# A change to a kernel

A Trainium2 kernel in raw Bass. Each change is traced through the code before it is run; then its result is given, and at the end why.

## The inputs

From the reference program:

~~~python
kernel_name = 'mk_conv_seq_d4_conv_nhwc256_r4_f5834a'
~~~

The reference program's inputs, by name, type and shape:

~~~text
x: float32 [32, 56, 56, 64]
L1_conv_w1: float32 [1, 1, 64, 128]
L1_conv_b1: float32 [128]
L1_conv_g1: float32 [128]
L1_conv_be1: float32 [128]
L1_conv_m1: float32 [128]
L1_conv_v1: float32 [128]
L1_conv_w2: float32 [3, 3, 4, 128]
L1_conv_b2: float32 [128]
L1_conv_g2: float32 [128]
L1_conv_be2: float32 [128]
L1_conv_m2: float32 [128]
L1_conv_v2: float32 [128]
L1_conv_w3: float32 [1, 1, 128, 64]
L1_conv_b3: float32 [64]
L2_conv_mask_matrix: float32 [64, 64, 64]
L2_conv_norm1_w: float32 [64]
L2_conv_norm1_b: float32 [64]
L2_conv_qkv_w: float32 [192, 64]
L2_conv_qkv_b: float32 [192]
L2_conv_rpb_table: float32 [225, 8]
L2_conv_proj_w: float32 [64, 64]
L2_conv_proj_b: float32 [64]
L2_conv_norm2_w: float32 [64]
L2_conv_norm2_b: float32 [64]
L2_conv_fc1_w: float32 [256, 64]
L2_conv_fc1_b: float32 [256]
L2_conv_fc2_w: float32 [64, 256]
L2_conv_fc2_b: float32 [64]
L3_conv_ln1_g: float32 [64]
L3_conv_ln1_b: float32 [64]
L3_conv_dw_w: float32 [3, 3, 1, 64]
L3_conv_dw_b: float32 [64]
L3_conv_dwln_g: float32 [64]
L3_conv_dwln_b: float32 [64]
L3_conv_off_w: float32 [64, 288]
L3_conv_off_b: float32 [288]
L3_conv_mask_w: float32 [64, 144]
L3_conv_mask_b: float32 [144]
L3_conv_inproj_w: float32 [64, 64]
L3_conv_inproj_b: float32 [64]
L3_conv_outproj_w: float32 [64, 64]
L3_conv_outproj_b: float32 [64]
L3_conv_ln2_g: float32 [64]
L3_conv_ln2_b: float32 [64]
L3_conv_fc1_w: float32 [64, 256]
L3_conv_fc1_b: float32 [256]
L3_conv_fc2_w: float32 [256, 64]
L3_conv_fc2_b: float32 [64]
~~~

## The kernel

This version passes the check below. Parts that the changes do not touch are left out, as marked.

~~~python
from contextlib import ExitStack
import numpy as np
import concourse.bass as bass
from concourse import mybir
F32 = mybir.dt.float32
BF16 = mybir.dt.bfloat16
ALU = mybir.AluOpType
ACT = mybir.ActivationFunctionType
AX = mybir.AxisListType
B, HW, C = 32, 56, 64
T = HW * HW
ROWS = 8
CH = HW // ROWS
N = ROWS * HW
# ... lines 15 to 18 left out
NW = HW // WIN
HEADS, HD = 8, 8
G, KP = 16, 9
UNITS = G * KP
PAIRS = UNITS // 2
OBLK = UNITS * 2 // 32
FBLK = -(-UNITS // 32)
# ... lines 26 to 31 left out
PAD = HW + 2
BASE = 1
XR = 68
# ... lines 35 to 51 left out
def build(nc, x, consts, coords, selb, out):
    with ExitStack() as ctx:
        def sb(name, shape, dt=F32):
            return ctx.enter_context(nc.sbuf_tensor(name, shape, dt))
        psum = ctx.enter_context(nc.psum_tensor("psum", [128, 8, 512], F32))
        sems = {}
        def S(name):
            if name not in sems:
                sems[name] = ctx.enter_context(nc.semaphore("s_" + name))
            return sems[name]
        K = sb("consts_sb", [128, NCOL])
        SELB = sb("selb_sb", [128, 8 * 3 * 128], BF16)
        def k(name, rows=128, lo=0, n=None, row0=0):
            at, size = COL[name]
            return K[row0:row0 + rows, at + lo:at + (size if n is None else lo + n)]
        ident = k("ident")
        xN = sb("xN", [TP, TILES, C])
# ... lines 69 to 93 stand in the diff
        work = sb("work", [128, 16 * N])
        area = [0]
        def take(n, rows=128):
            area[0] += n
            return work[0:rows, area[0] - n:area[0]]
# ... lines 99 to 104 stand in the diff
        area[0] = 0
# ... lines 106 to 118 stand in the diff
        O3 = sb("O3", [128, OBLK, N], BF16)
        orng = sb("orng", [TP, 2 * TPC])
# ... lines 121 to 127 left out
        def bank(b, rows=128, n=N, row0=0, at=0):
            return psum[row0:row0 + rows, b, at:at + n]
        def pair_of(b):
            return psum[:, b:b + 2, 0:N]
        def winview(ap, order):
            if order == "window":
                return ap.rearrange("p (w r c) -> p w r c", w=NW, r=ROWS)
            return ap.rearrange("p (r w c) -> p w r c", w=NW, r=ROWS)
# ... lines 136 to 143 left out
        def wait_apart(eng, sem, value):
            if id(eng) not in held:
                held[id(eng)] = eng.alloc_register("awaited")
            eng.reg_add(held[id(eng)], value - 1, 1)
            eng.wait_ge(S("consts"), 32)
            eng.wait_ge(sem, held[id(eng)])
        block = ctx.enter_context(nc.Block())
# ... lines 151 to 167 stand in the diff
            pe.sem_inc(S("y3_ps"), BASE)
            mm = nc.tensor.matmul
            def ln(name, src, c1):
# ... lines 171 to 180 stand in the diff
            pe.wait_ge(S("consts"), 32)
            passes = pe.alloc_register("passes_pe")
            pe.reg_mov(passes, 0)
            with pe.Fori(0, B) as i:
                pe.wait_ge(S("xN"), 16 * i + 16)
                wait_apart(pe, S("oN"), BASE + i * CH)
                for t in range(CH):
                    if t >= 2:
                        wait_apart(pe, S("xT"), i * CH + t - 1)
                    for u in range(TPC):
                        tile = t * TPC + u
                        nc.tensor.transpose(bank(1 + t % 2, C, TP, 0, TP * u), xN[:, tile, :], k("ident", TP, 0, TP)) \
# ... lines 193 to 197 left out
                nc.tensor.transpose(bank(3, C, C), g64[:, 128:192], k("ident", C, 0, C)).then_inc(S("attnT_ps"), 1)
                wait_apart(pe, S("attnT"), i + 1)
                wait_apart(pe, S("xT"), i * CH + CH)
                with pe.Fori(0, CH) as t:
                    c = i * CH + t
                    pe.wait_ge(S("h1"), BASE + c)
                    mm(bank(0), attnT[:], xT[:, bass.ds(t * N, N)], start=True, stop=True).then_inc(S("y0_ps"), 1)
# ... lines 205 to 238 stand in the diff
                            wait_apart(pe, S("prob"), c * NW + (w + 1))
# ... lines 240 to 245 left out
                        if e < NW:
                            w = e
                            ws = slice(64 * w, 64 * w + 64)
                            wait_apart(pe, S("kexp"), c * NW + (w + 1))
# ... lines 250 to 271 left out
                        if e >= 2:
                            w = e - 2
                            pe.wait_ge(S("o"), c * NW + (w + 1))
                            m = mm(bank(2, 64, 64, 0, 64 * w), oS2[:, w % 2, :], k("idft"), start=(w == 0),
                                   stop=(w == NW - 1), skip_group_check=True)
# ... lines 277 to 309 stand in the diff
                    m.then_inc(S("logits_ps"), 1)
                    for b in range(OBLK):
                        if b >= 4:
                            pe.wait_ge(S("orest"), c * OBLK + b - 3)
                        m = mm(bank(b % 4, 96), k("off", XR, 96 * b, 96), x1c[:], start=True, stop=True)
                        m.then_inc(S("off_ps"), 1)
# ... lines 316 to 319 left out
                    for f in range(FBLK):
                        pe.wait_ge(S("mX"), c1)
                        if f >= 2:
                            wait_apart(pe, S("maskE"), c * FBLK + f - 1)
                        for u in range(TPC):
                            m = nc.tensor.transpose(bank(4 + f % 2, 128, TP, 0, TP * u),
                                                    mX[:, u, 128 * f:128 * f + 128], k("ident", TP, 0, TP))
                        m.then_inc(S("mask_ps"), 1)
                    pe.wait_ge(S("osplit"), c * OBLK + OBLK)
                    pe.wait_ge(S("maskE"), c * FBLK + FBLK)
                    wait_apart(pe, S("npass"), c1)
                    todo = pe.value_load(npass[0:1, 0:1], min_val=1, max_val=PASSES)
                    with pe.Fori(0, todo) as h:
                        n = pe.snap(passes, min_val=0, max_val=PASSES * B * CH)
                        for P in range(PAIRS + 4):
                            if P < PAIRS:
                                pe.wait_ge(S("abs"), n * PAIRS + (P + BASE))
                                gs, ob, f = pair(P)
                                for kind in range(3):
                                    lo = ((P % 8) * 3 + kind) * 128
                                    m = mm(bank(kind), SELB[:, lo:lo + 128], O3[:, ob, :], start=True, stop=True)
                                m.then_inc(S("spread"), 1)
                            if P >= 4:
# ... lines 343 to 345 left out
                                if R % PPB == 0 and f >= 1:
                                    pe.wait_ge(S("T2"), n * FBLK + f)
# ... lines 348 to 355 left out
                            if 2 <= P < PAIRS + 2:
                                Q = P - 2
                                gs, ob, f = pair(Q)
                                if Q == 0:
                                    pe.wait_ge(S("imgW"), n + 1)
                                pe.wait_ge(S("hat"), n * PAIRS + Q + 1)
# ... lines 362 to 369 stand in the diff
                            m = mm(bank(0, C), k("outw", 128, 64 * f, 64), T2[:, f, :], start=(f == 0),
                                   stop=(f == FBLK - 1))
# ... lines 372 to 378 stand in the diff
                        m = nc.tensor.transpose(bank(0, TP, C, 0, C * u), y4c[:, TP * u:TP * u + TP], k("ident", C, 0, C))
                    m.then_inc(S("oN_ps"), 1)
        @block.scalar
        def _(act):
            act.sem_inc(S("abs"), BASE)
            act.sem_inc(S("h1"), BASE)
            fn = nc.scalar.activation
            cells = iter(range(16))
            def set_for(func):
                cell = next(cells)
                fn(probe[:, cell:cell + 1], k("eps2", 1), func)
            def ln(name, eps, c1):
                act.wait_ge(S(name + "_cen"), c1)
                fn(sq[:], bank(0, C), ACT.Square).then_inc(S(name + "_sq"), 1)
                set_for(ACT.Ln)
                act.wait_ge(S(name + "_var"), c1)
                fn(std[:], bank(1, C), ACT.Ln, bias=k(eps, C)).then_inc(S(name + "_ln"), 1)
                act.wait_ge(S(name + "_ln"), c1)
                fn(rstd[:], std[:], ACT.Exp, scale=-0.5).then_inc(S(name + "_r"), 1)
            def gelu(name, b1, c1):
                set_for(ACT.Gelu)
                act.wait_ge(S(name + "_h"), c1)
# ... lines 401 to 406 stand in the diff
            act.wait_ge(S("bn"), 4)
            passes = act.alloc_register("passes_act")
            act.reg_mov(passes, 0)
            with act.Fori(0, B) as i:
                for t in range(CH):
                    act.wait_ge(S("xT_ps"), i * TILES + TPC * (t + 1))
                    fn(xT[:, t * N:t * N + N], bank(1 + t % 2, C), ACT.Copy).then_inc(S("xT"), 1)
# ... lines 414 to 416 left out
                with act.Fori(0, CH) as t:
                    c = i * CH + t
                    act.wait_ge(S("y0_ps"), c + 1)
                    fn(y0T[:, bass.ds(t * N, N)], bank(0, C), ACT.Copy).then_inc(S("y0"), 1)
# ... lines 421 to 436 stand in the diff
                            act.wait_ge(S("probT_ps"), c * NW + (w + 1))
                            if w >= 2:
                                act.wait_ge(S("o_ps"), c * NW + (w - 1))
                            fn(pT[w % 2], bank((6, 1)[w % 2], 128, 512), ACT.Copy).then_inc(S("probT"), 1)
                        if e < NW:
                            w = e
                            act.wait_ge(S("shifted"), c * NW + (w + 1))
                            if w >= 2:
# ... lines 445 to 462 stand in the diff
                            act.wait_ge(S("off_ps"), c * OBLK + b + 1)
                            if b >= 2:
                                act.wait_ge(S("orest"), c * OBLK + b - 1)
                            fn(O3[0:32, b, :], bank(b % 4, 32), ACT.Copy)
                            fn(ohi[:, b % 2, :], bank(b % 4, 96), ACT.Copy).then_inc(S("ohi"), 1)
                        if b == 1:
                            act.wait_ge(S("mshift"), c1)
                            fn(eN, lg, ACT.Exp).then_inc(S("mexp"), 1)
                        if b >= 1:
                            act.wait_ge(S("orest"), c * OBLK + b)
                            if b >= 3:
                                act.wait_ge(S("osplit"), c * OBLK + b - 2)
                            fn(omid[:, (b - 1) % 2, :], orest[:, (b - 1) % 2, :], ACT.Copy).then_inc(S("omid"), 1)
                    for f in range(FBLK):
                        act.wait_ge(S("mask_ps"), c * FBLK + f + 1)
                        fn(maskE[:, f, :], bank(4 + f % 2), ACT.Copy).then_inc(S("maskE"), 1)
                    wait_apart(act, S("npass"), c1)
                    todo = act.value_load(npass[0:1, 0:1], min_val=1, max_val=PASSES)
                    with act.Fori(0, todo) as h:
                        n = act.snap(passes, min_val=0, max_val=PASSES * B * CH)
                        act.wait_ge(S("imgW"), n + 1)
                        for P in range(PAIRS):
                            act.wait_ge(S("spread"), n * PAIRS + P + 1)
                            if P >= 2:
                                act.wait_ge(S("hat"), n * PAIRS + P - 1)
# ... lines 488 to 495 stand in the diff
            dve.sem_inc(S("oN"), BASE)
            dve.sem_inc(S("y3"), BASE)
            v = nc.vector
            def ln(name, gamma, c1):
# ... lines 500 to 505 stand in the diff
                dve.wait_ge(S("bnsd"), j + 1)
                v.reciprocal(bnp[:, 6 + j:7 + j], bnp[:, 4 + j:5 + j]).then_inc(S("bnt"), 1)
                v.tensor_tensor(bnp[:, 8:9], b_, m_, ALU.subtract).then_inc(S("bnt"), 1)
                dve.wait_ge(S("bnt"), 2 * j + 2)
                v.tensor_tensor(bnp[:, 2 * j:2 * j + 1], bnp[:, 6 + j:7 + j], g_, ALU.mult).then_inc(S("bn"), 1)
                dve.wait_ge(S("bn"), 2 * j + 1)
                v.scalar_tensor_tensor(bnp[:, 2 * j + 1:2 * j + 2], bnp[:, 8:9], bnp[:, 2 * j:2 * j + 1], be_,
                                       ALU.mult, ALU.add).then_inc(S("bn"), 1)
# ... lines 514 to 520 stand in the diff
                dve.wait_ge(S("gram"), BASE + i + 1)
                v.tensor_reduce(g64[:, 192:193], bank(0, C, C), AX.X, ALU.max).then_inc(S("gmx"), 1)
                dve.wait_ge(S("gmx"), i + 1)
                v.tensor_scalar(g64[:, 193:194], g64[:, 192:193], -C ** -0.5, None, ALU.mult).then_inc(S("gmax"), 1)
# ... lines 525 to 527 left out
                v.scalar_tensor_tensor(g64[:, 128:192], g64[:, 0:64], g64[:, 195:196], k("ident", C, 0, C),
# ... lines 529 to 550 stand in the diff
                            w = e - 2
# ... lines 552 to 555 left out
                            v.tensor_tensor(by_head(oS), by_head(bank(7, 128, 64)),
                                            bc(st[:, w % 3, 5, :].rearrange("p (h o) -> p h o", o=1), (128, 8, 8)),
                                            ALU.mult).then_inc(S("on"), 1)
# ... lines 559 to 586 left out
                        if 1 <= e <= NW:
                            w = e - 1
                            dve.wait_ge(S("prob"), c * NW + (w + 1))
                            v.tensor_reduce(st[:, w % 3, 3, :], by_head(pS[w % 2]), AX.X, ALU.add).then_inc(S("ssum"), 1)
                            dve.wait_ge(S("ssum"), c * NW + (w + 1))
                            v.scalar_tensor_tensor(st[:, w % 3, 4, :], st[:, w % 3, 1, :], k("zeros2"),
                                                   st[:, w % 3, 3, :], ALU.mult, ALU.add).then_inc(S("ssum2"), 1)
# ... lines 594 to 596 left out
                    v.tensor_copy(winview(oT, "raster"), winview(bank(2, 64), "window")).then_inc(S("oT"), 1)
# ... lines 598 to 612 stand in the diff
                    for half in (0, 64):
                        for at in (LEAD, LEAD + 64):
# ... lines 615 to 624 stand in the diff
                    spread9 = lambda a: bc(mst[:, a, :].rearrange("p (t g o) -> p t g o", t=TPC, o=1), (TP, TPC, G, KP))
# ... lines 626 to 628 left out
                    v.tensor_tensor(by_group(lg), logits, spread9(0), ALU.subtract).then_inc(S("mshift"), 1)
# ... lines 630 to 633 left out
                    v.tensor_scalar(orng[:, TPC:], orng[:, TPC:], -1.0, None, ALU.mult).then_inc(S("orneg"), 1)
                    dve.wait_ge(S("orneg"), c1)
                    v.tensor_reduce(omost[:], orng[:], AX.X, ALU.max).then_inc(S("omost"), 1)
                    for b in range(OBLK + 1):
# ... lines 638 to 655 left out
                        if b == 2:
# ... lines 657 to 662 left out
                            v.tensor_tensor(by_group(mN), by_group(eN), spread9(2), ALU.mult).then_inc(S("mN"), 1)
# ... lines 664 to 666 left out
                            for f in range(FBLK):
                                ks = min(8, (UNITS - 32 * f) // 4)
                                for q in range(4):
                                    dst = mX[:, :, 128 * f + 32 * q:128 * f + 32 * q + 4 * ks] \
                                        .rearrange("p t (k c) -> p t k c", c=4)
                                    src = mN[:, :, 32 * f:32 * f + 4 * ks] \
# ... lines 673 to 678 stand in the diff
                    todo = dve.value_load(npass[0:1, 0:1], min_val=1, max_val=PASSES)
                    with dve.Fori(0, todo) as h:
                        n = dve.snap(passes, min_val=0, max_val=PASSES * B * CH)
                        for P in range(PAIRS + 4):
                            if 2 <= P < PAIRS + 2:
                                Q = P - 2
                                dve.wait_ge(S("sumx"), n * PAIRS + Q + 1)
                                if Q >= 2:
                                    dve.wait_ge(S("sumyd"), n * PAIRS + Q - 1)
                                v.tensor_tensor(prod[:, Q % 2], pair_of(3 + 2 * (Q % 2)), hY[:, Q % 2], ALU.mult) \
                                    .then_inc(S("prod"), 1)
                            if P < PAIRS:
# ... lines 691 to 697 stand in the diff
                                f = last_pair.index(P - 4)
                                dve.wait_ge(S("sumyd"), n * PAIRS + last_pair[f] + 1)
                                v.tensor_tensor(T2[:, f, :], bank(7), maskE[:, f, :], ALU.mult) \
                                    .then_inc(S("T2"), 1)
                        dve.wait_ge(S("y3_ps"), BASE + n + 1)
                        dve.wait_ge(S("y3i"), c1)
                        dve.wait_ge(S("y3"), BASE + n)
                        v.tensor_tensor(y3c[:], bank(0, C), y3c[:], ALU.add).then_inc(S("y3"), 1)
                        dve.reg_add(passes, passes, 1)
# ... lines 707 to 712 stand in the diff
                    dve.wait_ge(S("oN_ps"), c1)
                    dve.wait_ge(S("stored"), BASE * 16 + 16 * c)
                    v.tensor_copy(oN[:].rearrange("p t c -> p (t c)"), bank(0, TP, TPC * C)).then_inc(S("oN"), 1)
        @block.gpsimd
        def _(pool):
            pool.sem_inc(S("xinP"), BASE)
            g = nc.gpsimd
            g.memset(h1p[:], 0.0).then_inc(S("cleared"), 1)
# ... lines 721 to 728 stand in the diff
            with pool.Fori(0, B) as i:
# ... lines 730 to 736 stand in the diff
                        g.tensor_tensor(kexp[w % 2].rearrange("p (h m) -> p h m", h=HEADS),
                                        bc(kS[:, 64 * w:64 * w + 64].rearrange("p (o m) -> p o m", o=1), (128, 8, 64)),
# ... lines 739 to 748 stand in the diff
                    wait_apart(pool, S("npass"), c1)
                    todo = pool.value_load(npass[0:1, 0:1], min_val=1, max_val=PASSES)
                    with pool.Fori(0, todo) as h:
                        n = pool.snap(passes, min_val=0, max_val=PASSES * B * CH)
                        wait_apart(pool, S("img"), BASE + i * CH + CH)
                        wait_apart(pool, S("y3_ps"), BASE + n)
                        g.tensor_copy(ycol[:], K[:, bass.ds(COL["yneg"][0] + t + h * (WROWS // 8), 1)])
                        g.tensor_copy(imgW[:], imgF[:, :, bass.ds(t * ROWS + h * WROWS, WROWS)]).then_inc(S("imgW"), 1)
                        pool.reg_add(passes, passes, 1)
def kernel(**inp):
# ... lines 759 to 773 left out
    w2 = np.zeros((128, 9, 128), f)
# ... lines 775 to 815 left out
    dw = np.zeros((64, 9, 128), f)
# ... lines 817 to 843 left out
    for n, e in EPS.items():
        put(n, np.full((128, 1), e, f))
    p = np.arange(128)
    sy = np.zeros((128, 60), f)
    sy[p, 28 + p // WROWS] = 1
# ... lines 849 to 855 stand in the diff
        sel[0:3, 4 * j + 2, j, 0, 64:128] = 1
        sel[0:3, 4 * j + 1, j, 1] = 1
        sel[0:3, 4 * j + 3, j, 2] = 1
    sel = sel.reshape(128, -1).astype(ml_dtypes.bfloat16)
# ... lines 860 to 867 left out
~~~

## The check

Each version is built for the chip and then run in the instruction-level simulator with its race detector on. The run must end, and the outputs must be finite and agree with the reference within bounds. A version can fail by a data race, a semaphore race, a deadlock, NaN or inf, wrong values, a read of memory that it has not written, or a refusal by the build. The simulator fills memory that was never written with NaN and refuses most reads of bytes that still belong to an earlier tile.

## Change 1, to the kernel above

~~~diff
--- before.py
+++ after.py
@@ -69,25 +69,23 @@
         shared = sb("shared", [128, T])
         xT = shared[0:C, :]
         T2 = shared[:, 0:FBLK * N].rearrange("p (f n) -> p f n", f=FBLK)
-        y0T = sb("y0T", [C, T])
+        y0T = sb("y0T", [C, T + N])
         y2T = y0T
-        h1p = sb("h1p", [128, PAD, PAD])
-        xinP = sb("xinP", [C, PAD, PAD])
+        h1p = sb("h1p", [128, PAD + ROWS, PAD])
+        xinP = sb("xinP", [C, PAD + ROWS, PAD])
         imgF = sb("imgF", [128, C, CYC])
         imgW = sb("imgW", [128, C, WROWS])
         bnp = sb("bnp", [128, 9])
         g64 = sb("g64", [C, 3 * 64 + 4])
         attnT = sb("attnT", [C, 2 * C])
-        h2c = sb("h2c", [128, N])
         y1c = sb("y1c", [C, N])
         y2a = sb("y2a", [C, N])
-        y2c = sb("y2c", [C, N])
         y3c = y2a
-        y4c = sb("y4c", [C, N])
         sq = sb("sq", [C, N])
         rstd = sb("rstd", [C, N])
         std = sb("std", [C, N])
         xn = sb("xn", [C, N])
+        y4c = std
         probe = sb("probe", [1, 16])
         ln_out = sb("ln_out", [C, N])
         dwc = y1c
@@ -99,6 +97,8 @@
         XS, xwN, qS, kS = take(N), take(N, 64), take(N), take(N)
         sS = take(512)
         kexp, dS, pS, pT = ([take(512), take(512)] for _ in range(4))
+        h2c = kexp[0][:, 0:N]
+        sqN, stdN, rstdN, xnN, xin, y2c, y1t = (a[0:C, 0:N] for a in (sS, *dS, *pS, *pT))
         oT = take(N, C)
         vS = take(256).rearrange('p (b m) -> p b m', b=2)
         oS = take(64)
@@ -106,13 +106,14 @@
         lg, eN, mN = (take(TPC * UNITS, TP).rearrange("p (t u) -> p t u", t=TPC) for _ in range(3))
         orest = take(2 * N, 96).rearrange("p (b n) -> p b n", b=2)
         mX = take(TPC * FBLK * 128, TP).rearrange("p (t r) -> p t r", t=TPC)
+        sqB, stdB, rstdB, xnB = (take(N, C) for _ in range(4))
         area[0] = 0
-        aX, hX = (take(2 * N).rearrange("p (b n) -> p b n", b=2) for _ in range(2))
+        aX = take(2 * N).rearrange("p (b n) -> p b n", b=2)
         aY, hY, prod = (take(4 * N).rearrange("p (b s n) -> p b s n", b=2, s=2) for _ in range(3))
         st = sb("st", [128, 3, 6, 8])
         oS2 = sb("oS2", [128, 2, 64])
         gl = sb("gl", [128, 2, N])
-        xin = sb("xin", [C, N])
+        hX = [shared[:, FBLK * N:(FBLK + 2) * N].rearrange("p (s n) -> p s n", s=2), gl]
         x1c = sb("x1c", [XR, N])
         ohi = sb("ohi", [96, 2, N], BF16)
         omid = sb("omid", [96, 2, N], BF16)
@@ -151,17 +152,22 @@
         @block.sync
         def _(sp):
             sp.sem_inc(S("stored"), BASE * 16)
+            sp.sem_inc(S("coords"), BASE * 16)
             sp.dma_start(K[:], consts).then_inc(S("consts"), 16)
             sp.dma_start(SELB[:], selb).then_inc(S("consts"), 16)
             with sp.Fori(0, B) as i:
                 sp.wait_ge(S("gram"), BASE + i)
                 sp.dma_start(xN[:], x_dram[i]).then_inc(S("xN"), 16)
+                sp.wait_ge(S("coords"), BASE * 16 + 16 * (CH + 1) * i)
+                sp.dma_start(x1c[64:XR, :], coords[:, 0:N]).then_inc(S("coords"), 16)
                 with sp.Fori(0, CH) as t:
                     c = i * CH + t
-                    sp.dma_start(x1c[64:XR, :], coords[:, bass.ds(t * N, N)]).then_inc(S("coords"), 16)
+                    sp.wait_ge(S("off_ps"), OBLK * (c + 1))
+                    sp.dma_start(x1c[64:XR, :], coords[:, bass.ds((t + 1) * N, N)]).then_inc(S("coords"), 16)
                     sp.wait_ge(S("oN"), BASE + c + 1)
                     sp.dma_start(out_dram[i, :, bass.ds(t * TPC, TPC), :], oN[:]).then_inc(S("stored"), 16)
             sp.wait_ge(S("stored"), BASE * 16 + 16 * B * CH)
+            sp.wait_ge(S("coords"), BASE * 16 + 16 * B * (CH + 1))
         @block.tensor
         def _(pe):
             pe.sem_inc(S("gram"), BASE)
@@ -171,10 +177,54 @@
                 mm(bank(0, C), k("center", C), src, start=True, stop=True).then_inc(S(name + "_cen"), 1)
                 wait_apart(pe, S(name + "_sq"), c1)
                 mm(bank(1, C), k("mean", C), sq[:], start=True, stop=True).then_inc(S(name + "_var"), 1)
-            def mlp(name, src, w1, w2, c1):
+            def dwconv(t):
+                for tap in range(9):
+                    m = mm(bank(5), k("dw", C, 128 * tap, 128),
+                           xinP[:, bass.ds(t * ROWS + tap // 3, ROWS), tap % 3:tap % 3 + HW],
+                           start=(tap == 0), stop=(tap == 8))
+                m.then_inc(S("dw_ps"), 1)
+            def dwln(d1):
+                wait_apart(pe, S("dw"), d1)
+                mm(bank(6, C), k("center", C), dwc[:], start=True, stop=True).then_inc(S("dl_cen"), 1)
+                wait_apart(pe, S("dl_sq"), d1)
+                mm(bank(7, C), k("mean", C), sqB, start=True, stop=True).then_inc(S("dl_var"), 1)
+            def conv(t, taps):
+                for tap in taps:
+                    m = mm(bank(6), k("w2", 128, 128 * tap, 128),
+                           h1p[:, bass.ds(t * ROWS + tap // 3, ROWS), tap % 3:tap % 3 + HW],
+                           start=(tap == 0), stop=(tap == 8))
+                if 8 in taps:
+                    m.then_inc(S("h2_ps"), 1)
+            def conv3(d):
+                pe.wait_ge(S("h2"), d)
+                mm(bank(7, C), k("w3"), h2c, start=True, stop=True).then_inc(S("y1_ps"), 1)
+            def n1_center(d):
+                wait_apart(pe, S("y1"), d)
+                mm(bank(6, C), k("center", C), y1c[:], start=True, stop=True).then_inc(S("n1_cen"), 1)
+            def n1_square(d):
+                wait_apart(pe, S("n1_sq"), d)
+                mm(bank(7, C), k("mean", C), sqN, start=True, stop=True).then_inc(S("n1_var"), 1)
+            def turn(d):
+                wait_apart(pe, S("xs"), d)
+                for w in range(NW):
+                    m = nc.tensor.transpose(bank(6, 64, 64, 0, 64 * w), XS[0:64, 64 * w:64 * w + 64],
+                                            k("ident", 64, 0, 64))
+                m.then_inc(S("xw_ps"), 1)
+            def fourier(d):
+                wait_apart(pe, S("xw"), d)
+                for w in range(NW):
+                    m = mm(bank(7, 64, 64, 64, 64 * w), xwN[:, 64 * w:64 * w + 64], k("dft", 64),
+                           start=(w == 0), stop=(w == NW - 1), skip_group_check=True)
+                m.then_inc(S("xf_ps"), 1)
+            def queries_keys(d):
+                pe.wait_ge(S("xf"), d)
+                mm(bank(6), k("wq"), XS, start=True, stop=True).then_inc(S("qk_ps"), 1)
+                mm(bank(7), k("wk"), XS, start=True, stop=True).then_inc(S("qk_ps"), 1)
+            def mlp(name, src, w1, w2, c1, between=lambda: None):
                 wait_apart(pe, S(name + "_in"), c1)
                 mm(bank(2), k(w1, C, 0, 128), src, start=True, stop=True)
                 mm(bank(3), k(w1, C, 128, 128), src, start=True, stop=True).then_inc(S(name + "_h"), 1)
+                between()
                 pe.wait_ge(S(name + "_gelu"), c1)
                 mm(bank(4, C), k(w2, 128, 0, 64), gl[:, 0, :], start=True, stop=False)
                 mm(bank(4, C), k(w2, 128, 64, 64), gl[:, 1, :], start=False, stop=True).then_inc(S(name + "_out"), 1)
@@ -205,34 +255,16 @@
                     pe.wait_ge(S("y0"), c + 1)
                     mm(bank(1), k("w1", C), y0T[:, bass.ds(t * N, N)], start=True, stop=True).then_inc(S("h1_ps"), 1)
                 wait_apart(pe, S("h1"), BASE + i * CH + CH)
+                d0 = i * (CH + 1) + 1
+                conv(0, range(9))
+                for step in (conv3, n1_center, n1_square, turn, fourier, queries_keys):
+                    step(d0)
                 with pe.Fori(0, CH) as t:
                     c = i * CH + t
                     c1 = c + 1
                     pe.wait_ge(S("xinP"), BASE + c)
                     pe.wait_ge(S("img"), BASE + c)
-                    for tap in range(9):
-                        m = mm(bank(2), k("w2", 128, 128 * tap, 128),
-                               h1p[:, bass.ds(t * ROWS + tap // 3, ROWS), tap % 3:tap % 3 + HW],
-                               start=(tap == 0), stop=(tap == 8))
-                    m.then_inc(S("h2_ps"), 1)
-                    pe.wait_ge(S("h2"), c1)
-                    mm(bank(3, C), k("w3"), h2c[:], start=True, stop=True).then_inc(S("y1_ps"), 1)
-                    wait_apart(pe, S("y1"), c1)
-                    ln("n1", y1c[:], c1)
-                    wait_apart(pe, S("xs"), c1)
-                    for w in range(NW):
-                        m = nc.tensor.transpose(bank(2, 64, 64, 0, 64 * w), XS[0:64, 64 * w:64 * w + 64],
-                                                k("ident", 64, 0, 64))
-                    m.then_inc(S("xw_ps"), 1)
-                    wait_apart(pe, S("xw"), c1)
-                    for w in range(NW):
-                        m = mm(bank(3, 64, 64, 64, 64 * w), xwN[:, 64 * w:64 * w + 64], k("dft", 64),
-                               start=(w == 0), stop=(w == NW - 1), skip_group_check=True)
-                    m.then_inc(S("xf_ps"), 1)
-                    pe.wait_ge(S("xf"), c1)
-                    mm(bank(0), k("wq"), XS, start=True, stop=True).then_inc(S("qk_ps"), 1)
-                    mm(bank(1), k("wk"), XS, start=True, stop=True).then_inc(S("qk_ps"), 1)
-                    pe.wait_ge(S("q"), c1)
+                    pe.wait_ge(S("q"), i * (CH + 1) + (t + 1))
                     for e in range(NW + 2):
                         if 1 <= e <= NW:
                             w = e - 1
@@ -277,33 +309,40 @@
                             if w < NW - 1:
                                 m.then_inc(S("idft"), 1)
                     m.then_inc(S("oT_ps"), 1)
+                    d1 = pe.snap(i * (CH + 1) + (t + 2))
+                    conv(t + 1, range(0, 3))
                     wait_apart(pe, S("oT"), c1)
                     mm(bank(3, C), k("proj", C), oT, start=True, stop=True).then_inc(S("proj_ps"), 1)
+                    conv(t + 1, range(3, 6))
                     wait_apart(pe, S("y2a"), c1)
-                    ln("n2", y2a[:], c1)
-                    mlp("m2", ln_out[:], "fc1", "fc2", c1)
+                    mm(bank(0, C), k("center", C), y2a[:], start=True, stop=True).then_inc(S("n2_cen"), 1)
+                    conv(t + 1, range(6, 9))
+                    wait_apart(pe, S("n2_sq"), c1)
+                    mm(bank(1, C), k("mean", C), sq[:], start=True, stop=True).then_inc(S("n2_var"), 1)
+                    conv3(d1)
+                    mlp("m2", ln_out[:], "fc1", "fc2", c1, lambda: n1_center(d1))
+                    n1_square(d1)
                     wait_apart(pe, S("y2"), c1)
-                    ln("l1", y2c[:], c1)
+                    ln("l1", y2c, c1)
+                    turn(d1)
+                    fourier(d1)
                     wait_apart(pe, S("xin"), c1)
                     for r in range(ROWS):
                         for half in (0, 64):
                             m = mm(bank(5, HW, C, half, C * r), xin[:, HW * r:HW * r + HW], k("inw", C),
                                    start=(r == 0), stop=(r == ROWS - 1), skip_group_check=True)
                     m.then_inc(S("img_ps"), 1)
+                    queries_keys(d1)
                 wait_apart(pe, S("xinP"), BASE + i * CH + CH)
+                pe.wait_ge(S("img"), BASE + i * CH + CH)
+                dwconv(0)
+                dwln(i * (CH + 1) + 1)
                 with pe.Fori(0, CH) as t:
                     c = i * CH + t
                     c1 = c + 1
                     pe.wait_ge(S("oN"), BASE + c)
-                    for tap in range(9):
-                        m = mm(bank(2), k("dw", C, 128 * tap, 128),
-                               xinP[:, bass.ds(t * ROWS + tap // 3, ROWS), tap % 3:tap % 3 + HW],
-                               start=(tap == 0), stop=(tap == 8))
-                    m.then_inc(S("dw_ps"), 1)
-                    wait_apart(pe, S("dw"), c1)
-                    ln("dl", dwc[:], c1)
-                    pe.wait_ge(S("x1"), c1)
-                    wait_apart(pe, S("coords"), 16 * c + 16)
+                    pe.wait_ge(S("x1"), i * (CH + 1) + (t + 1))
+                    wait_apart(pe, S("coords"), (i * (CH + 1) + t) * 16 + (16 + BASE * 16))
                     for u in range(TPC):
                         m = mm(bank(4 + u, TP, 2 * UNITS), x1c[:, TP * u:TP * u + TP], k("mask", XR),
                                start=True, stop=True)
@@ -362,8 +401,8 @@
                                 if Q >= 2:
                                     pe.wait_ge(S("prod"), n * PAIRS + Q - 1)
                                 for s in (0, 1):
-                                    m = mm(bank(3 + 2 * (Q % 2) + s), imgW[64 * s:64 * s + 64, 4 * gs[s]:4 * gs[s] + 4, :],
-                                           hX[64 * s:64 * s + 64, Q % 2, :], start=True, stop=True)
+                                    m = mm(bank(3 + 2 * (Q % 2) + s), imgW[:, 4 * gs[s]:4 * gs[s] + 4, :],
+                                           hX[Q % 2][:, s, :], start=True, stop=True)
                                 m.then_inc(S("sumx"), 1)
                         pe.wait_ge(S("T2"), n * FBLK + FBLK)
                         for f in range(FBLK):
@@ -372,7 +411,12 @@
                         m.then_inc(S("y3_ps"), 1)
                         pe.reg_add(passes, passes, 1)
                     wait_apart(pe, S("y3"), BASE + pe.snap(passes, min_val=1, max_val=PASSES * B * CH))
-                    ln("l2", y3c[:], c1)
+                    mm(bank(0, C), k("center", C), y3c[:], start=True, stop=True).then_inc(S("l2_cen"), 1)
+                    d1 = pe.snap(i * (CH + 1) + (t + 2))
+                    dwconv(t + 1)
+                    wait_apart(pe, S("l2_sq"), c1)
+                    mm(bank(1, C), k("mean", C), sq[:], start=True, stop=True).then_inc(S("l2_var"), 1)
+                    dwln(d1)
                     mlp("m3", ln_out[:], "f1", "f2", c1)
                     wait_apart(pe, S("y4"), c1)
                     for u in range(TPC):
@@ -401,6 +445,34 @@
                 for j in range(2):
                     m = fn(gl[:, j, :], bank(2 + j), ACT.Gelu, bias=k(b1, 128, j, 1))
                 m.then_inc(S(name + "_gelu"), 1)
+            def h2(d):
+                act.wait_ge(S("h2_ps"), d)
+                fn(h2c, bank(6), ACT.Relu, bias=bnp[:, 3:4], scale=bnp[:, 2:3]).then_inc(S("h2"), 1)
+            def n1(d):
+                act.wait_ge(S("n1_cen"), d)
+                fn(sqN, bank(6, C), ACT.Square).then_inc(S("n1_sq"), 1)
+                act.wait_ge(S("n1_var"), d)
+                fn(stdN, bank(7, C), ACT.Ln, bias=k("eps2", C)).then_inc(S("n1_ln"), 1)
+                act.wait_ge(S("n1_ln"), d)
+                fn(rstdN, stdN, ACT.Exp, scale=-0.5).then_inc(S("n1_r"), 1)
+            def keys(d):
+                act.wait_ge(S("xf_ps"), d)
+                fn(XS[64:128, :], bank(7, 64, N, 64), ACT.Copy).then_inc(S("xf"), 1)
+                act.wait_ge(S("qk_ps"), 2 * d)
+                fn(kS, bank(7), ACT.Copy).then_inc(S("k"), 1)
+            def dwsq(d1):
+                act.wait_ge(S("dl_cen"), d1)
+                fn(sqB, bank(6, C), ACT.Square).then_inc(S("dl_sq"), 1)
+                act.wait_ge(S("dl_var"), d1)
+                fn(stdB, bank(7, C), ACT.Ln, bias=k("eps3", C)).then_inc(S("dl_ln"), 1)
+                act.wait_ge(S("dl_ln"), d1)
+                fn(rstdB, stdB, ACT.Exp, scale=-0.5).then_inc(S("dl_r"), 1)
+            def dwbias(d1):
+                act.wait_ge(S("dw_ps"), d1)
+                fn(dwc[:], bank(5, C), ACT.Identity, bias=k("dwb", C)).then_inc(S("dw"), 1)
+            def x1(d1):
+                act.wait_ge(S("dl_n"), d1)
+                fn(x1c[0:64, :], xnB, ACT.Gelu, bias=k("dwbeta", C)).then_inc(S("x1"), 1)
             act.wait_ge(S("consts"), 32)
             for j in range(2):
                 fn(bnp[:, 4 + j:5 + j], k("bn", 128, 5 * j + 4, 1), ACT.Sqrt, bias=k("epsb")).then_inc(S("bnsd"), 1)
@@ -421,16 +493,13 @@
                     act.wait_ge(S("h1_ps"), c + 1)
                     fn(h1p[:, bass.ds(t * ROWS + 1, ROWS), 1:1 + HW], bank(1).rearrange("p (r c) -> p r c", c=HW),
                        ACT.Relu, bias=bnp[:, 1:2], scale=bnp[:, 0:1]).then_inc(S("h1"), 1)
+                d0 = i * (CH + 1) + 1
+                for step in (h2, n1, keys):
+                    step(d0)
                 with act.Fori(0, CH) as t:
                     c = i * CH + t
                     c1 = c + 1
-                    act.wait_ge(S("h2_ps"), c1)
-                    fn(h2c[:], bank(2), ACT.Relu, bias=bnp[:, 3:4], scale=bnp[:, 2:3]).then_inc(S("h2"), 1)
-                    ln("n1", "eps2", c1)
-                    act.wait_ge(S("xf_ps"), c1)
-                    fn(XS[64:128, :], bank(3, 64, N, 64), ACT.Copy).then_inc(S("xf"), 1)
-                    act.wait_ge(S("qk_ps"), 2 * c + 2)
-                    fn(kS, bank(1), ACT.Copy).then_inc(S("k"), 1)
+                    act.wait_ge(S("xinP"), BASE + c)
                     for e in range(NW + 1):
                         if e >= 1:
                             w = e - 1
@@ -445,18 +514,24 @@
                                 act.wait_ge(S("ssum"), c * NW + (w - 1))
                             fn(pS[w % 2], dS[w % 2], ACT.Exp)
                             fn(st[:, w % 3, 1, :], st[:, w % 3, 0, :], ACT.Exp, scale=-1.0).then_inc(S("prob"), 1)
-                    ln("n2", "eps2", c1)
+                    d1 = act.snap(i * (CH + 1) + (t + 2))
+                    act.wait_ge(S("n2_cen"), c1)
+                    fn(sq[:], bank(0, C), ACT.Square).then_inc(S("n2_sq"), 1)
+                    h2(d1)
+                    act.wait_ge(S("n2_var"), c1)
+                    fn(std[:], bank(1, C), ACT.Ln, bias=k("eps2", C)).then_inc(S("n2_ln"), 1)
+                    act.wait_ge(S("n2_ln"), c1)
+                    fn(rstd[:], std[:], ACT.Exp, scale=-0.5).then_inc(S("n2_r"), 1)
                     gelu("m2", "fc1b", c1)
+                    n1(d1)
                     ln("l1", "eps3", c1)
+                    keys(d1)
+                dwbias(i * (CH + 1) + 1)
+                dwsq(i * (CH + 1) + 1)
+                x1(i * (CH + 1) + 1)
                 with act.Fori(0, CH) as t:
                     c = i * CH + t
                     c1 = c + 1
-                    act.wait_ge(S("dw_ps"), c1)
-                    fn(dwc[:], bank(2, C), ACT.Identity, bias=k("dwb", C)).then_inc(S("dw"), 1)
-                    ln("dl", "eps3", c1)
-                    set_for(ACT.Gelu)
-                    act.wait_ge(S("dl_n"), c1)
-                    fn(x1c[0:64, :], xn[:], ACT.Gelu, bias=k("dwbeta", C)).then_inc(S("x1"), 1)
                     set_for(ACT.Exp)
                     for b in range(OBLK + 1):
                         if b < OBLK:
@@ -488,8 +563,18 @@
                             fn(aX[:, P % 2, :], bank(0), ACT.Abs, bias=k("xneg"))
                             fn(aY[:, P % 2], pair_of(1), ACT.Abs, bias=ycol[:]).then_inc(S("abs"), 1)
                         act.reg_add(passes, passes, 1)
-                    ln("l2", "eps3", c1)
+                    d1 = act.snap(i * (CH + 1) + (t + 2))
+                    act.wait_ge(S("l2_cen"), c1)
+                    fn(sq[:], bank(0, C), ACT.Square).then_inc(S("l2_sq"), 1)
+                    set_for(ACT.Ln)
+                    dwbias(d1)
+                    act.wait_ge(S("l2_var"), c1)
+                    fn(std[:], bank(1, C), ACT.Ln, bias=k("eps3", C)).then_inc(S("l2_ln"), 1)
+                    act.wait_ge(S("l2_ln"), c1)
+                    fn(rstd[:], std[:], ACT.Exp, scale=-0.5).then_inc(S("l2_r"), 1)
+                    dwsq(d1)
                     gelu("m3", "f1b", c1)
+                    x1(d1)
         @block.vector
         def _(dve):
             dve.sem_inc(S("img"), BASE)
@@ -500,6 +585,28 @@
                 dve.wait_ge(S(name + "_r"), c1)
                 v.scalar_tensor_tensor(xn[:], bank(0, C), k(gamma, C), rstd[:], ALU.mult, ALU.mult) \
                     .then_inc(S(name + "_n"), 1)
+            def dwnorm(d1):
+                dve.wait_ge(S("dl_r"), d1)
+                v.scalar_tensor_tensor(xnB, bank(6, C), k("dwg", C), rstdB, ALU.mult, ALU.mult) \
+                    .then_inc(S("dl_n"), 1)
+            def residual(t, d):
+                dve.wait_ge(S("y1_ps"), d)
+                v.scalar_tensor_tensor(y1t, bank(7, C), k("b3", C), y0T[:, bass.ds(t * N, N)], ALU.add, ALU.add) \
+                    .then_inc(S("y1r"), 1)
+                dve.wait_ge(S("y1r"), d)
+                v.tensor_scalar(y1c[:], y1t, 0.0, None, ALU.max).then_inc(S("y1"), 1)
+            def windows_in(d):
+                dve.wait_ge(S("n1_r"), d)
+                v.scalar_tensor_tensor(xnN, bank(6, C), k("n1w", C), rstdN, ALU.mult, ALU.mult).then_inc(S("n1_n"), 1)
+                dve.wait_ge(S("n1_n"), d)
+                v.tensor_scalar(winview(XS[0:64, :], "window"), winview(xnN, "raster"), k("n1b", C), None,
+                                ALU.add).then_inc(S("xs"), 1)
+            def turned(d):
+                dve.wait_ge(S("xw_ps"), d)
+                v.tensor_copy(xwN, bank(6, 64)).then_inc(S("xw"), 1)
+            def queries(d):
+                dve.wait_ge(S("qk_ps"), 2 * d - 1)
+                v.tensor_scalar(qS, bank(6), k("bq"), HD ** -0.5, ALU.add, ALU.mult).then_inc(S("q"), 1)
             dve.wait_ge(S("consts"), 32)
             for j in range(2):
                 b_, g_, be_, m_, v_ = (k("bn", 128, 5 * j + q, 1) for q in range(5))
@@ -514,7 +621,7 @@
                 dve.wait_ge(S("bn"), 2 * j + 2)
             v.memset(O3[96:128], 0.0).then_inc(S("cleared_rows"), 1)
             dve.wait_ge(S("cleared_rows"), 1)
-            dve.wait_ge(S("cleared"), 5)
+            dve.wait_ge(S("cleared"), 6)
             passes = dve.alloc_register("passes_dve")
             dve.reg_mov(passes, 0)
             with dve.Fori(0, B) as i:
@@ -529,22 +636,13 @@
                                        ALU.mult, ALU.add).then_inc(S("attn"), 1)
                 dve.wait_ge(S("attnT_ps"), i + 1)
                 v.tensor_copy(attnT[:, 0:C], bank(3, C, C)).then_inc(S("attnT"), 1)
+                d0 = i * (CH + 1) + 1
+                residual(0, d0)
+                for step in (windows_in, turned, queries):
+                    step(d0)
                 with dve.Fori(0, CH) as t:
                     c = i * CH + t
                     c1 = c + 1
-                    dve.wait_ge(S("y1_ps"), c1)
-                    v.scalar_tensor_tensor(y4c[:], bank(3, C), k("b3", C), y0T[:, bass.ds(t * N, N)], ALU.add, ALU.add) \
-                        .then_inc(S("y1r"), 1)
-                    dve.wait_ge(S("y1r"), c1)
-                    v.tensor_scalar(y1c[:], y4c[:], 0.0, None, ALU.max).then_inc(S("y1"), 1)
-                    ln("n1", "n1w", c1)
-                    dve.wait_ge(S("n1_n"), c1)
-                    v.tensor_scalar(winview(XS[0:64, :], "window"), winview(xn[:], "raster"), k("n1b", C), None,
-                                    ALU.add).then_inc(S("xs"), 1)
-                    dve.wait_ge(S("xw_ps"), c1)
-                    v.tensor_copy(xwN, bank(2, 64)).then_inc(S("xw"), 1)
-                    dve.wait_ge(S("qk_ps"), 2 * c + 1)
-                    v.tensor_scalar(qS, bank(0), k("bq"), HD ** -0.5, ALU.add, ALU.mult).then_inc(S("q"), 1)
                     by_head = lambda ap: ap.rearrange("p (h m) -> p h m", h=HEADS)
                     for e in range(NW + 2):
                         if e >= 2:
@@ -598,15 +696,20 @@
                     dve.wait_ge(S("proj_ps"), c1)
                     v.scalar_tensor_tensor(y2a[:], bank(3, C), k("projb", C), y1c[:], ALU.add, ALU.add) \
                         .then_inc(S("y2a"), 1)
+                    d1 = dve.snap(i * (CH + 1) + (t + 2))
                     ln("n2", "n2w", c1)
                     dve.wait_ge(S("n2_n"), c1)
                     v.tensor_scalar(ln_out[:], xn[:], k("n2b", C), None, ALU.add).then_inc(S("m2_in"), 1)
+                    dve.wait_ge(S("y2a"), c1)
+                    residual(t + 1, d1)
                     dve.wait_ge(S("m2_out"), c1)
-                    v.scalar_tensor_tensor(y2c[:], bank(4, C), k("fc2b", C), y2a[:], ALU.add, ALU.add) \
+                    v.scalar_tensor_tensor(y2c, bank(4, C), k("fc2b", C), y2a[:], ALU.add, ALU.add) \
                         .then_inc(S("y2"), 1)
+                    windows_in(d1)
                     ln("l1", "l1g", c1)
                     dve.wait_ge(S("l1_n"), c1)
-                    v.tensor_scalar(xin[:], xn[:], k("l1b", C), None, ALU.add).then_inc(S("xin"), 1)
+                    v.tensor_scalar(xin, xn[:], k("l1b", C), None, ALU.add).then_inc(S("xin"), 1)
+                    turned(d1)
                     dve.wait_ge(S("img_ps"), c1)
                     inb = bc(k("inb").rearrange("p (o c) -> p o c", o=1), (128, ROWS, C))
                     src = bank(5, 128, 512).rearrange("p (r c) -> p r c", c=C)
@@ -615,10 +718,11 @@
                             dst = imgF[half:half + HW, :, bass.ds(t * ROWS + at, ROWS)].rearrange("p c r -> p r c")
                             m = v.tensor_tensor(dst, src[half:half + HW], inb[half:half + HW], ALU.add)
                     m.then_inc(S("img"), 1)
+                    queries(d1)
+                dwnorm(i * (CH + 1) + 1)
                 with dve.Fori(0, CH) as t:
                     c = i * CH + t
                     c1 = c + 1
-                    ln("dl", "dwg", c1)
                     dve.wait_ge(S("logits_ps"), c1)
                     by_group = lambda ap: ap.rearrange("p t (g q) -> p t g q", q=KP)
                     logits = by_group(psum[0:TP, 4:4 + TPC, 0:UNITS])
@@ -673,6 +777,9 @@
                                         .rearrange("p t (k c) -> p t k c", c=4)[:, :, :, q:q + 1]
                                     m = v.tensor_copy(dst, bc(src, (TP, TPC, ks, 4)))
                             m.then_inc(S("mX"), 1)
+                    for b in range(2):
+                        v.memset(hX[b][64:128, 0, :], 0.0)
+                        v.memset(hX[b][0:64, 1, :], 0.0)
                     v.tensor_scalar(y3c[:], y2T[:, bass.ds(t * N, N)], k("outb", C), None, ALU.add) \
                         .then_inc(S("y3i"), 1)
                     wait_apart(dve, S("npass"), c1)
@@ -691,7 +798,10 @@
                                 dve.wait_ge(S("abs"), n * PAIRS + (P + 1 + BASE))
                                 if P >= 2:
                                     dve.wait_ge(S("prod"), n * PAIRS + P - 1)
-                                v.tensor_scalar(hX[:, P % 2, :], aX[:, P % 2, :], 1.0, 1.0, ALU.min, ALU.subtract)
+                                for s in (0, 1):
+                                    half = slice(64 * s, 64 * s + 64)
+                                    v.tensor_scalar(hX[P % 2][half, s, :], aX[half, P % 2, :], 1.0, 1.0, ALU.min,
+                                                    ALU.subtract)
                                 v.tensor_scalar(hY[:, P % 2], aY[:, P % 2], 1.0, 1.0, ALU.min, ALU.subtract) \
                                     .then_inc(S("hat"), 1)
                             if P - 4 in last_pair:
@@ -707,6 +817,7 @@
                     ln("l2", "l2g", c1)
                     dve.wait_ge(S("l2_n"), c1)
                     v.tensor_scalar(ln_out[:], xn[:], k("l2b", C), None, ALU.add).then_inc(S("m3_in"), 1)
+                    dwnorm(dve.snap(i * (CH + 1) + (t + 2)))
                     dve.wait_ge(S("m3_out"), c1)
                     v.scalar_tensor_tensor(y4c[:], bank(4, C), k("f2b", C), y3c[:], ALU.add, ALU.add) \
                         .then_inc(S("y4"), 1)
@@ -721,8 +832,9 @@
             g.memset(xinP[:], 0.0).then_inc(S("cleared"), 1)
             g.memset(imgF[:], 0.0).then_inc(S("cleared"), 1)
             g.memset(attnT[:], 0.0).then_inc(S("cleared"), 1)
+            g.memset(y0T[:, T:], 0.0).then_inc(S("cleared"), 1)
             g.memset(imgW[:], 0.0).then_inc(S("cleared"), 1)
-            pool.wait_ge(S("cleared"), 5)
+            pool.wait_ge(S("cleared"), 6)
             pool.wait_ge(S("consts"), 32)
             passes = pool.alloc_register("passes_pool")
             pool.reg_mov(passes, 0)
@@ -730,7 +842,7 @@
                 with pool.Fori(0, CH) as t:
                     c = i * CH + t
                     c1 = c + 1
-                    pool.wait_ge(S("k"), c1)
+                    pool.wait_ge(S("k"), i * (CH + 1) + (t + 1))
                     for w in range(NW):
                         if w >= 2:
                             pool.wait_ge(S("score_ps"), c * NW + (w - 1))
@@ -739,10 +851,10 @@
                                         bc(k("hmask").rearrange("p (h o) -> p h o", o=1), (128, 8, 64)),
                                         ALU.mult).then_inc(S("kexp"), 1)
                     wait_apart(pool, S("y2"), c1)
-                    g.tensor_copy(y2T[:, bass.ds(t * N, N)], y2c[:]).then_inc(S("y2T"), 1)
+                    g.tensor_copy(y2T[:, bass.ds(t * N, N)], y2c).then_inc(S("y2T"), 1)
                     wait_apart(pool, S("xin"), c1)
                     g.tensor_copy(xinP[:, bass.ds(t * ROWS + 1, ROWS), 1:1 + HW],
-                                  xin[:].rearrange("p (r c) -> p r c", c=HW)).then_inc(S("xinP"), 1)
+                                  xin.rearrange("p (r c) -> p r c", c=HW)).then_inc(S("xinP"), 1)
                 with pool.Fori(0, CH) as t:
                     c = i * CH + t
                     c1 = c + 1
@@ -849,7 +961,9 @@
     put("sumy", sy)
     put("xneg", -(p % 64).astype(f)[:, None])
     put("yneg", -((8 * np.arange(CH + WROWS // 8)[None] + (p % WROWS)[:, None] - LEAD) % 64).astype(f))
-    coords = np.stack([np.tile(np.arange(HW), HW), np.repeat(np.arange(HW), HW), np.ones(T), np.ones(T)]).astype(f)
+    coords = np.ones((4, T + N), f)
+    coords[0] = np.arange(T + N) % HW
+    coords[1] = np.arange(T + N) // HW
     sel = np.zeros((4, 32, 8, 3, 128), f)
     for j in range(8):
         sel[0:3, 4 * j, j, 0, 0:64] = 1
~~~

### Trace

**1. The diff, hunk by hunk.**
- Buffers: y0T gets N more columns; h1p and xinP get ROWS more rows. h2c, xin and y2c move into `work`, and y4c becomes `std`.
- Aliases: h2c = kexp[0]; sqN, stdN, rstdN, xnN, xin, y2c, y1t = sS, dS0, dS1, pS0, pS1, pT0, pT1. sqB..xnB follow mX; hX becomes a piece of `shared` plus `gl`.
- Sync: coords are prefetched one chunk ahead, seeded with BASE*16.
- Tensor: chunk t+1's conv, n1, turn, fourier and q/k (banks 6, 7) run inside chunk t. The dw conv (bank 5) and its norm (banks 6, 7) run inside the previous chunk. Counts go by i*(CH+1)+t+1.
- Tensor sumx: K is 128, with hX zero-padded per half.
- Scalar, vector: matching helpers, and memsets of hX.
- Pool: sixth `cleared`, k count, moved sources. Host: coords [4, T+N].

**2. Shapes and space.** HW = 56, N = 448, CH = 7, NW = 7, TPC = 4, TP = 112, FBLK = 5. First area: 1792+512+4096+448+256+64 = 7168 = 16*N. Second: 1728+896+2560+1792 = 6976. Third: 896+3*1792 = 6272. hX[0] is `shared[2240:3136]`, exactly to T. Four buffers of 1792 bytes leave, against 1856+1856+1792 added, so SBUF shrinks.

**3. Does the extra chunk t+1 = 7 run out of bounds or read NaN?** conv(7) and dwconv(7) read rows 56 to 65 of 66, and both buffers are cleared whole. residual(7) reads y0T[3136:3584], cleared by `g.memset(y0T[:, T:], 0.0)`; vector waits cleared 6, which counts six memsets. coords[:, 3136:3584] lies in T+N. In range.

**4. Coords counts.** Image 0: seed 16, first DMA gives 32, and the tensor wait at t=0 is (0)*16+32 = 32. t=6 needs 128, given by the DMA issued in t=5. Image 1 starts from 16+128 = 144, goes to 160, and the wait is 8*16+32 = 160. Each DMA in the chunk loop is issued after `off_ps` 9*(c+1), and that chunk's matmuls needed the previous full count; each image's first DMA waits for the full `coords` count itself, so one is in flight. Rows 64:68 are read by mask and off, both before the last off_ps.

**5. Aliases inside the attention loop.**
- h2c over kexp[0]: scalar waits h2_ps, issued after all score matmuls; pool rewrites it only after `k`, which follows conv3 on tensor.
- y1t over pT1: vector waits y1_ps, after the o matmuls.
- xnN over pS0: vector writes after n1_r. Scalar's next pS0 write follows keys(d), which waited xf_ps, downstream of xs.
- xin over pS1 and y2c over pT0: pool reads them; scalar's `act.wait_ge(S("xinP"), BASE + c)` holds the next chunk. The tensor reads of xin precede the next scores, on which scalar's `shifted` wait rests.
- y1c: y2a reads it before residual(t+1) rewrites it, both on vector, with a y2a wait between. These hold.

**6. Circular waits?** Chunk t: scalar does n2 square, h2, n2 Ln, gelu m2, n1, l1, keys. Tensor does n2 center, conv, n2 var, conv3, fc1, n1 center, fc2, n1 square, l1, turn, fourier, img, q/k. h2_ps needs nothing from n2_sq except issue order ahead of it. n1_sq comes after m2_gelu, and tensor asks for it after m2_out. Vector does m2_in, residual, y2, windows_in, l1, xin, turned, img, queries, matching. The second loop: l2_cen, dw_ps, l2_var, dl_cen, dl_var, m3 also goes round without a cycle.

**7. Bank reuse in steady state.** turn overwrites bank 6 after xs, and n1's square was read before n1_var. q and k go into 6 and 7 after xw and xf. In the next trip tensor waits `pe.wait_ge(S("q"), i * (CH + 1) + (t + 1))` first. Bank 7's key copy precedes kexp, which precedes scores and o. That wait on q is what frees bank 6 for the probT transposes.

**8. Who makes that wait after the last trip?** At t=6, d1 = i*8+8, and vector's tail is:
`m.then_inc(S("img"), 1)` and then `queries(d1)`, which waits qk_ps 2*d1-1 and reads `bank(6)`.
Tensor leaves the loop and runs `wait_apart(pe, S("xinP"), BASE + i * CH + CH)`, `pe.wait_ge(S("img"), BASE + i * CH + CH)`, `dwconv(0)` into bank 5, then `dwln(i * (CH + 1) + 1)`: wait dw, then `mm(bank(6, C), k("center", C), dwc[:], ...)`.
For i=0, is q = 8 implied by any of these?
- xinP = 8 comes from pool after vector's xin, which is before queries.
- img = 8 is incremented by vector before queries(8).
- dw = 1 comes from scalar's dwbias after dw_ps. Scalar's preceding keys(8) waits xf_ps and qk_ps 16, both by tensor.
None carries vector's q increment. The next wait on q is in image 1 and asks for 9. Nothing orders the vector read of all 128 partitions of bank 6 against the tensor write of partitions 0:64 there. The PSUM page makes two engines on one bank and quadrant a collision, and the overwritten values are read too. In time the vector read will probably be first, since nine matmuls and an activation lie between, but only duration separates them.

**9. Is bank 7 exposed alike?** Scalar's copy of bank 7 in keys(8) stands before dwbias on the same engine, so dw covers it. Bank 5 is covered by img. Only bank 6 is open.

**10. Phase change in `work`.** mX (2624..5184) covers part of xin (4864..5376); vector writes it after dl_r, downstream of tensor's xinP wait. sqB (5184..5632) covers ends of xin and y2c; it is written after dl_cen, covered likewise. prod (4480..6272) covers sqB and stdB; dwsq comes after y3. xnB starts at 6528, outside prod.

**11. hX and gl.** gl's last readers are the fc2 matmuls; vector passed m2_out or m3_out before the memsets. `shared` above 2240 holds xT, whose readers finished before h1. Partition starts are 0 and 64 and K=128 is legal; zero halves meet imgW, which is cleared and finite. y4c over std: vector writes after l2_r, and scalar writes std again after a later center.

**12. Into the next image.** dwnorm(8) reads bank 6 ahead of y4 and oN on vector; tensor waits oN before going on, so conv(0) is safe.

**13. Weighing.** Waits, ranges and aliases hold except the last trip's queries read of bank 6 against the first center matmul of dwln. It exists in every image, and the printed lines are complete there. The values would likely be right, so a race report is the expected first failure; doubt remains only about how the detector judges accesses far apart in time.

Verdict before the run: it fails with a data race (chance of passing: 17 in 100).

### Result

The version failed with a data race.

~~~text
PsumBankConflict: PSUM bank conflict (core 0): PE WRITE(psum) and the earlier DVE READ(psum) both use PSUM bank 6, partitions 0-31, and nothing orders them: the earlier instruction is DVE instruction #629 and engine PE is only synchronized with DVE instructions through #628.
Prior Instruction I-3132 : DVE TensorScalarPtr wait:S[s_qk_ps]>=R[DVE_tmp_3129] out=[dt.float32@work_set+896:[[7168, 128], [1, 448]]] in=[dt.float32@psum_set+3072:[[4096, 128], [1, 448]], dt.float32@consts_sb_set+1999:[[6516, 128], [1, 1]], 0.3535533905932738] op0=AluOpType.add reverse0=False op1=AluOpType.mult reverse1=False apply_transpose=False is_tensor_scalar_addr=False is_scalar_tensor_tensor=False is_tensor_tensor_scan=False negate_second_output=False  update:S[s_q]++1
Current Instruction I-751 :  PE Matmult wait:S[s_dw]>=R[PE_awaited] out=[dt.float32@psum_set+3072:[[4096, 64], [1, 448]]] in=[dt.float32@y1c_set:[[448, 64], [1, 448]], dt.float32@consts_sb_set+1483:[[6516, 64], [1, 64]]] start_tensor_calc=True stop_tensor_calc=True tile_size=(64, 64) tile_position=(0, 0)  update:S[s_dl_cen]++1
~~~

## Trying a fix

Step 8 found it: DVE #629, updating `s_q`, is the last trip's `queries(d1)` reading bank 6; PE's writer, updating `s_dl_cen`, is the center matmul of `dwln`. PE is synchronized only through #628. Tensor needs the image's final q count before that matmul.

~~~diff
--- before.py
+++ after.py
@@ -336,4 +336,5 @@
                 wait_apart(pe, S("xinP"), BASE + i * CH + CH)
                 pe.wait_ge(S("img"), BASE + i * CH + CH)
+                pe.wait_ge(S("q"), i * (CH + 1) + (CH + 1))
                 dwconv(0)
                 dwln(i * (CH + 1) + 1)
~~~

Each image adds eight q increments, so the count is 8 for image 0 and 16 for image 1, reached only by the last `queries`. Its qk_ps increments are issued before the new wait, so no cycle arises. Later bank 6 reads are covered by x1 and oN. The remaining risk is a second fault in the later phase, hidden so far, especially through the many aliases in `work` or left-out lines. Chance of passing: 82 in 100.

The patched version passed the check.

The run confirms that the added q wait is enough for this check; the patched version was not run on a chip. The patch cures the fault. It gives up any overlap of `dwconv(0)` with that read; between `dwconv(0)` and `dwln` the wait would serve too. "Later bank 6 reads are covered by x1 and oN" is false of `pair_of(3 + 2 * (Q % 2))`, whose bank 6 reads y3 covers before the next `dwln`, and of the `logits` reads of bank 6, which tensor's wait for `mX` covers before the next write there.

## Why change 1 failed

The PSUM page of the Trainium skill gives the rule: engines must be ordered on one bank and quadrant. Before the change q went to bank 0, and `pe.wait_ge(S("q"), c1)` followed in every trip. An overlap on a chip would be a collision, and an early write would spoil q. The extra chunk's q is discarded; whether a chip would ever overlap them is unclear (not run).

The trace in hindsight. The verdict was right, and step 8 decided it.

Step 13's "Waits, ranges and aliases hold except" is too wide: where a chunk takes more than one pass, nothing orders vector's `y3c` read of bank 0 before the next pass's first spread matmul there. The first kernel has this gap too, the patched version keeps it, and the check passed without reporting it. A tensor wait for y3 at `BASE + n` at the head of each pass would close it.

Step 10 gives xin as 4864..5376, which is all of pS1; xin has 448 columns and ends at 5312. It is also false in "sqB (5184..5632) covers ends of xin and y2c": y2c starts at 5376, so sqB covers its first 256 columns. Its "prod (4480..6272) covers sqB and stdB" leaves out the first 192 columns of rstdB, which starts at 6080. Its ordering argument covers these too.

The result settles the doubt of step 13 about accesses far apart in time: the checker judges by synchronization. Steps 5 and 7 lean partly on left-out attention lines.

To carry over. When a loop is software-pipelined so that each trip prepares the next, check the final trip's extra work: the ordering that a wait at the next trip's head gave must also hold after the loop, before the PSUM bank or buffer is reused, through a wait of its own where no other wait already gives it.
